# A change to a kernel

A Trainium2 kernel in raw Bass. Each change is traced through the code before it is run; then its result is given, and at the end why.

## The inputs

From the reference program:

~~~python
kernel_name = 'mk_seq_postln_d1_jaxref_r8_ee2948'
_drawn_inputs = setup_inputs
def setup_inputs(seed: int=0):
    np.random.seed(seed)
    _w = jnp.asarray
    def _L0_attn_setup():
        import jax, jax.numpy as jnp
        import numpy as np
        D_MODEL = 128
        N_HEADS = 16
        SEQ_LEN = 256
        BATCH = 4
        D_HEAD = D_MODEL // N_HEADS
        key = jax.random.key(seed)
        ks = jax.random.split(key, 5)
        s = 1.0 / np.sqrt(D_MODEL)
        x = jax.random.normal(ks[0], (BATCH, SEQ_LEN, D_MODEL), dtype=jnp.float32)
        W_qkv = jax.random.uniform(ks[1], (3 * D_MODEL, D_MODEL), jnp.float32, -s, s)
        b_qkv = jax.random.uniform(ks[2], (3 * D_MODEL,), jnp.float32, -s, s)
        W_o = jax.random.uniform(ks[3], (D_MODEL, D_MODEL), jnp.float32, -s, s)
        b_o = jax.random.uniform(ks[4], (D_MODEL,), jnp.float32, -s, s)
        return {'x': x, 'W_qkv': W_qkv, 'b_qkv': b_qkv, 'W_o': W_o, 'b_o': b_o}
    _L0_attn_in = _L0_attn_setup()
    def _L0_ffn_setup():
        import jax, jax.numpy as jnp
        import numpy as np
        B, T, D = (2, 256, 128)
        DCD = 512
        RET = 128
        NEXP = 512
        NKEYS = 64
        H = 4
        KPH = 8
        key = jax.random.key(seed)
        ks = jax.random.split(key, 10)
        s = lambda k, shape, scale: jax.random.normal(k, shape, jnp.float32) * scale
        return {'hidden_states': jax.random.normal(ks[0], (B, T, D), jnp.float32), 'Wg': s(ks[1], (D, DCD), 0.02), 'bg': jnp.zeros((DCD,), jnp.float32), 'Wu': s(ks[2], (D, DCD), 0.02), 'bu': jnp.zeros((DCD,), jnp.float32), 'Wd': s(ks[3], (DCD, D), 0.02), 'bd': jnp.zeros((D,), jnp.float32), 'Wq': s(ks[4], (D, RET * H), 0.02), 'keys': s(ks[5], (H, NKEYS, 2, RET // 2), 0.02), 'down_embed': s(ks[6], (NEXP, D), 0.02), 'up_embed': s(ks[7], (NEXP, D), 0.02)}
    _L0_ffn_in = _L0_ffn_setup()
    _d = {'L0_attn_x': _L0_attn_in['x'], 'L0_attn_W_qkv': _L0_attn_in['W_qkv'], 'L0_attn_b_qkv': _L0_attn_in['b_qkv'], 'L0_attn_W_o': _L0_attn_in['W_o'], 'L0_attn_b_o': _L0_attn_in['b_o'], 'L0_ffn_Wg': _L0_ffn_in['Wg'], 'L0_ffn_bg': _L0_ffn_in['bg'], 'L0_ffn_Wu': _L0_ffn_in['Wu'], 'L0_ffn_bu': _L0_ffn_in['bu'], 'L0_ffn_Wd': _L0_ffn_in['Wd'], 'L0_ffn_bd': _L0_ffn_in['bd'], 'L0_ffn_Wq': _L0_ffn_in['Wq'], 'L0_ffn_keys': _L0_ffn_in['keys'], 'L0_ffn_down_embed': _L0_ffn_in['down_embed'], 'L0_ffn_up_embed': _L0_ffn_in['up_embed']}
    _x0 = _d['L0_attn_x']
    _d['L0_attn_x'] = jax.random.normal(jax.random.fold_in(jax.random.key(seed), 1), (4, 1024, 128), dtype=_x0.dtype)
    del _x0
    return _d
def setup_inputs(seed=0):
    import zlib
    import numpy as np
    out = dict(_drawn_inputs(seed))
    spreads = {'L0_ffn_bg': (0.0, 0.8), 'L0_ffn_bu': (0.0, 0.8), 'L0_ffn_bd': (0.0, 0.1)}
    factors = {'L0_ffn_Wg': 4.416,
     'L0_ffn_Wu': 4.35,
     'L0_ffn_Wd': 3.949,
     'L0_ffn_Wq': 8.0,
     'L0_ffn_keys': 8.0,
     'L0_ffn_down_embed': 7.049,
     'L0_ffn_up_embed': 7.42}
    for name, (base, spread) in spreads.items():
        noise = np.random.default_rng([zlib.crc32(name.encode()), seed]).standard_normal(out[name].shape)
        drawn = base * np.exp(spread * noise) if base else spread * noise
        out[name] = jnp.asarray(drawn.astype(out[name].dtype))
    for name, factor in factors.items():
        out[name] = (out[name] * factor).astype(out[name].dtype)
    return out
~~~

## The kernel

This version passes the check below. Parts that the changes do not touch are left out, as marked.

~~~python
from contextlib import ExitStack
import concourse.bass as bass
from concourse import mybir
F32 = mybir.dt.float32
BF16 = mybir.dt.bfloat16
U32 = mybir.dt.uint32
ALU = mybir.AluOpType
ACT = mybir.ActivationFunctionType
AX = mybir.AxisListType
P = 128
BATCH, SEQ, D = 4, 1024, 128
HEADS, DH = 16, 8
TOKENS = BATCH * SEQ
TILES = TOKENS // P
CHUNK = 512
CHUNKS = TOKENS // CHUNK
TPC = CHUNK // P
HG = 4
GH = HEADS // HG
GROUPS = BATCH * HG
PARTS = 3
SPLIT_ROWS = PARTS * PARTS * DH
M_ROW = SPLIT_ROWS
VW = DH + 1
# ... lines 25 to 32 left out
SM_SCALE = float(DH) ** -0.5
# ... lines 34 to 37 left out
for _half, _tiles in ((0, (0, 1)), (0, (2, 3)), (1, (0, 1)), (1, (2, 3)), (1, (4, 5)), (1, (6, 7))):
    _at, _off = [], 0
    for _j in _tiles:
        _q0 = max(P * _j, CHUNK * _half)
        _w = CHUNK * (_half + 1) - _q0
# ... lines 43 to 49 left out
DIAG_UNITS = [k for k, (h, at, w) in enumerate(UNITS) if at[0][0] >= 4 * h]
SPG = NU * GH
MPG = len(DIAG_UNITS) * GH
MAXC = []
for _i in range(SEQ // P - 1, -1, -1):
    _end = P * (_i + 1)
    for _part, (_c0, _c1) in enumerate([(0, CHUNK), (CHUNK, _end)] if _end > CHUNK else [(0, _end)]):
        for _hh in range(GH):
            MAXC.append((_i, _part, _hh, _c0, _c1))
CPG = len(MAXC)
AHEAD = 20
GROUP_ORDER = "psxxxpxxsxxsxsxpxspxxsxxpxxxspxxssxxsxpxsxxxsxpxxxsxspsxxsxpxxsxsxxsxpxxsxpxsxsxsxsx"
CARRIED = 4
# ... lines 63 to 68 stand in the diff
M_STEPS = 6
NCAND = 2 * KPH + 2 * (KPH - 2)
PE_ORDER = ("out3-1 hid1+1 sim3+1 sum+2 mix0 exp0+1 hid2+1 hid3+1 exp1+1 exp2+1 mix1 out0 out1 mix2 exp3+1 "
             "turn+2 mix3 sim0+2 out2 sim1+2 hid0+2 sim2+2").split()
# ... lines 73 to 78 left out
def step_of(word):
    name = word.rstrip("+-0123456789")
    rest = word[len(name):]
    at = next((i for i, ch in enumerate(rest) if ch in "+-"), len(rest))
    return name, int(rest[:at]) if at else None, int(rest[at:]) if at < len(rest) else 0
# ... lines 84 to 102 left out
    return sum(item[0] == "up" for item in RING_ITEMS[:n + 1])
def wait_alone(eng, signal, value, done):
    if not isinstance(value, int):
        value = eng.to_reg(value)
# ... lines 107 to 113 stand in the diff
    r_scr = nc.dram_tensor("r_scr", [BATCH, P, P], F32).ap()
    with ExitStack() as ctx:
        def sb(name, shape, dt=F32):
            return ctx.enter_context(nc.sbuf_tensor(name, shape, dt))
        def sem(name):
            return ctx.enter_context(nc.semaphore(name))
        ps = ctx.enter_context(nc.psum_tensor("ps", [P, 8, 512], F32))
# ... lines 121 to 133 left out
        bo_col = sb("bo_col", [P, 1])
# ... lines 135 to 137 left out
        x_loaded = [sem(f"x_loaded{u}") for u in range(2)]
# ... lines 139 to 145 left out
        xT_ready = sem("xT_ready")
        xT_read = sem("xT_read")
        qk_ready = sem("qk_ready")
        v_ready = sem("v_ready")
        q_read = sem("q_read")
        v_read = sem("v_read")
        r_made = sem("r_made")
        p2_made = sem("p2_made")
        p3_made = sem("p3_made")
        qk_stored = [sem(f"qk_stored{u}") for u in range(2)]
        p3_stored = [sem(f"p3_stored{u}") for u in range(2)]
        pads_made = sem("pads_made")
        xop_loaded = [sem(f"xop_loaded{u}") for u in range(2)]
        sop_loaded = [sem(f"sop_loaded{u}") for u in range(2)]
        mrow_loaded = [sem(f"mrow_loaded{u}") for u in range(2)]
        mx_ready = sem("mx_ready")
        mx_read = sem("mx_read")
        m_chain = sem("m_chain")
        m_stored = sem("m_stored")
        v_staged = sem("v_staged")
        s_ready = sem("s_ready")
# ... lines 167 to 169 left out
        o_read = sem("o_read")
        o_stored = [sem(f"o_stored{h}") for h in range(2)]
        xb_made = sem("xb_made")
# ... lines 173 to 210 left out
        x_chunks = x.rearrange("b (h t p) d -> (b h) p t d", h=SEQ // CHUNK, p=P)
        out_chunks = out.rearrange("b (h t p) d -> (b h) p t d", h=SEQ // CHUNK, p=P)
        xbT = sb("xbT", [P, CHUNKS, CHUNK])
        dn = sb("dn", [P, BATCH, P])
        attO = sb("attO", [P, 2, CHUNK])
        rcpB = sb("rcpB", [P, 2, CHUNK])
        Os = sb("Os", [P, 2, CHUNK])
        def load_dens(eng, b):
            for g in range(HG):
                src = o_scr[b * HG + g].rearrange("(h r) t -> h r t", r=32)[:, DH, :].rearrange("h (k t) -> h k t", t=P)
                eng.dma_start(dn[32 * g:32 * g + 32, b, :], src).then_inc(dn_loaded, 16)
        def load_att(eng, c):
            b, u = divmod(c, 2)
            rows = o_scr[b * HG:(b + 1) * HG].rearrange("g (h r) t -> (g h) r t", r=32)
            eng.dma_start(attO[:, u, :], rows[:, 0:DH, CHUNK * u:CHUNK * (u + 1)]).then_inc(att_loaded[u], 16)
            each = r_scr[b].rearrange("(h k) t -> h (k t)", k=SEQ // P)[:, CHUNK * u:CHUNK * (u + 1)]
# ... lines 227 to 233 stand in the diff
            return q_scr[bass.ds(b * HG, HG), :, s, :, CHUNK * u:CHUNK * (u + 1)].rearrange("n h d t -> (n h) d t")
        def k_part(b, u, s):
            return k_scr[bass.ds(b * HG, HG), :, s, :, CHUNK * u:CHUNK * (u + 1)].rearrange("n h d t -> (n h) d t")
# ... lines 237 to 254 stand in the diff
            wqkv_nat = sa("wqkv_nat", [P, 3, P])
            wo_nat = sa("wo_nat", [P, P])
            down_nat = sa("down_nat", [P, FC, D])
            wq_nat = sa("wq_nat", [P, F])
# ... lines 259 to 261 left out
            xin = sa("xin", [P, 2, TPC, D])
            xT = sa("xT", [P, 2, CHUNK])
            qf = sa("qf", [P, 2, 2, CHUNK])
            rf = sa("rf", [P, 2, 2, CHUNK])
            with nc.Block() as block:
                @block.sync
                def _(sp):
                    for signal in (*qk_stored, v_ready, p3_made, s_ready, *o_stored, o_read):
                        sp.sem_inc(signal, ONE)
                    sp.dma_start(down_nat[:], down.rearrange("(c p) d -> p c d", p=P)).then_inc(prep_loaded, 16)
                    sp.dma_start(wq_nat[:], Wq).then_inc(prep_loaded, 16)
                    sp.dma_start(wo_nat[:], W_o).then_inc(prep_loaded, 16)
                    sp.wait_ge(kbd_zeroed, 1)
                    for p in range(2):
                        for h in range(RH):
# ... lines 277 to 281 left out
                    sp.dma_start(Wd_sb[:], Wd.rearrange("(c p) d -> p c d", p=P)).then_inc(wts_loaded, 16)
                    sp.dma_start(up_sb[:], up.rearrange("(c p) d -> p c d", p=P)).then_inc(wts_loaded, 16)
                    for i, bias in enumerate((bg, bu)):
                        sp.dma_start(bgu[:, i, :], bias.rearrange("(c p) -> p c", p=P),
# ... lines 286 to 292 stand in the diff
                        sp.wait_ge(p3_stored[u], 32)
                    sp.wait_ge(pads_made, 2)
                    load_parts(sp, Qx[:, 0], Kx[:, 0], bass.ds(0, 1), xop_loaded[0])
                    sp.wait_ge(wts_loaded, 16 * 7)
                @block.gpsimd
                def _(pool):
                    pool.memset(ident[:], 0.0).then_inc(consts_made, 1)
                    pool.wait_ge(consts_made, 1)
                    pool.affine_select(out=ident[:], in_=ident[:], compare_op=ALU.not_equal, fill=1.0, base=0,
                                       pattern=[[1, P]], channel_multiplier=-1).then_inc(consts_made, 1)
                    pool.memset(kbdT[:], 0.0).then_inc(kbd_zeroed, 1)
                    pool.memset(vaug[:], 1.0).then_inc(consts_made, 1)
                    pool.memset(mhalf[:], -0.5)
# ... lines 306 to 328 stand in the diff
                    bqkv = b_qkv.rearrange("(w p) -> p w", w=3)
                    act.dma_start(bqk[:], bqkv[:, 0:2], allow_slow_non_contiguous=True).then_inc(wqkv_loaded, 16)
                    act.dma_start(bo_col[:], b_o.rearrange("(p o) -> p o", o=1),
                                  allow_slow_non_contiguous=True).then_inc(wqkv_loaded, 16)
                    act.dma_start(bv_row[:], b_qkv.rearrange("(w d) -> w d", w=3)[2:3, :].broadcast_to([P, D])).then_inc(wqkv_loaded, 16)
                    for u in range(2):
                        act.dma_start(xin[:, u, :, :], x_chunks[u]).then_inc(x_loaded[u], 16)
                    def turned_weights(n, bank, dst):
                        act.wait_ge(wT_ready, n)
                        src = ps[:, bank, 0:dst.free_size()]
                        if len(dst.shape) == 3:
                            src = src.rearrange("p (a b) -> p a b", b=P)
                        act.activation(dst, src, ACT.Copy).then_inc(wT_read, 1)
# ... lines 342 to 367 stand in the diff
                @block.tensor
                def _(pe):
                    pe.wait_ge(consts_made, 2)
                    pe.wait_ge(wqkv_loaded, 64)
                    for w in range(3):
                        mm = pe.transpose(ps[:, 0, P * w:P * (w + 1)], wqkv_nat[:, w, :], ident[:])
                    mm.then_inc(wT_ready, 1)
                    pe.wait_ge(wT_read, 1)
                    def turn(b, u):
                        n = 2 * b + u
                        pe.wait_ge(x_loaded[u], 16 * b + 16)
                        pe.wait_ge(xT_read, n + 1)
                        for t in range(TPC):
                            mm = pe.transpose(ps[:, u, P * t:P * (t + 1)], xin[:, u, t, :], ident[:])
                        mm.then_inc(xT_ready, 1)
                    def project(b, u):
                        n = 2 * b + u
                        pe.wait_ge(xT_read, n + 1 + FREE)
                        for w in range(2):
                            pe.wait_ge(q_read, 2 * n + w + 1)
                            pe.matmul(ps[:, 2 + 2 * w + u, :], WqkvT[:, w, :], xT[:, u, :],
                                      start=True, stop=True).then_inc(qk_ready, 1)
                        pe.wait_ge(v_read, n + 1)
                        for t in range(TPC):
                            mm = pe.matmul(ps[:, 6 + u, P * t:P * (t + 1)], xT[:, u, P * t:P * (t + 1)],
# ... lines 393 to 399 stand in the diff
                        project(b, 1)
                    turn(BATCH - 1, 1)
                    project(BATCH - 1, 0)
                    project(BATCH - 1, 1)
                    pe.wait_ge(xT_read, 2 * BATCH + FREE)
                    pe.wait_ge(q_read, 4 * BATCH + 2 * FREE)
                    pe.wait_ge(prep_loaded, 16 * 11)
                    pe.wait_ge(consts_made, 4)
                    pe.matmul(ps[:, 1, 0:P], wo_nat[:], center[:], start=True, stop=True).then_inc(wT_ready, 1)
                    for bank, blocks in ((2, [down_nat[:, c, :] for c in range(4)]),
                                         (3, [wq_nat[:, P * c:P * (c + 1)] for c in range(4)]),
                                         (4, [kbdT[:, c, :] for c in range(4)])):
                        for c in range(4):
                            mm = pe.transpose(ps[:, bank, P * c:P * (c + 1)], blocks[c], ident[:])
                        mm.then_inc(wT_ready, 1)
                    pe.wait_ge(wT_read, 5)
                    for c in range(4):
                        mm = pe.matmul(ps[:, 5, P * c:P * (c + 1)], WqT[:, c, :], kbd[:, c, :], start=True, stop=True)
                    mm.then_inc(wT_ready, 1)
                @block.vector
                def _(dve):
                    dve.sem_inc(xT_read, FREE)
                    dve.sem_inc(v_read, FREE)
                    dve.memset(Qx[:], 0.0).then_inc(pads_made, 1)
                    dve.wait_ge(consts_made, 3)
                    dve.wait_ge(wqkv_loaded, 64)
# ... lines 426 to 432 stand in the diff
                    def split(b, u):
# ... lines 434 to 454 stand in the diff
                    split(BATCH - 1, 0)
                    split(BATCH - 1, 1)
        with ExitStack() as phase:
            def sa(name, shape, dt=F32):
                return phase.enter_context(nc.sbuf_tensor(name, shape, dt))
            probs = sa("probs", [P, 2, GH, 2 * CHUNK])
            Vg = sa("Vg", [P, 2, SEQ // P, GH, VW])
            tri = sa("tri", [P, CHUNK])
            junk = sa("junk", [P, 4, CHUNK], BF16)
            mx = sa("mx", [P, GH, SEQ // P, 2])
            mm_ = sa("rowmax", [P, 32])
            mr = sa("mr", [P, 32])
            msp = sa("msp", [P, PARTS * 32], BF16)
            mT = sa("mT", [P, PARTS * 32], BF16)
            with nc.Block() as block:
                @block.sync
                def _(sp):
                    def m_rows(g, u, reg):
# ... lines 473 to 475 left out
                        src = m_scr[reg].rearrange("n (b c) (s r) -> b (n s) c r", b=4, s=PARTS)
                        for blk in range(4):
                            dst = Qa[M_ROW:M_ROW + PARTS, u, :, :].rearrange(
                                "s h (i b r) -> s b (h i) r", b=4, r=32)[:, blk]
                            sp.dma_start(dst, src[blk]).then_inc(mrow_loaded[u], 16)
                    load_parts(sp, Qx[:, 1], Kx[:, 1], bass.ds(1, 1), xop_loaded[1])
# ... lines 482 to 489 stand in the diff
                        sp.wait_ge(qk_stored[u], STORES * 16 * BATCH + 32 + ONE)
                        sp.wait_ge(p3_stored[u], 32 * (BATCH - 1))
                    m_rows(0, 0, bass.ds(0, 1))
                    def store_o(n, half):
                        sp.wait_ge(o_read, 2 * n + half + 1 + ONE)
                        sp.dma_start(o_scr[bass.ds(n, 1), :, CHUNK * half:CHUNK * (half + 1)].rearrange(
                            "n p t -> (n p) t"), Os[:, half, :]).then_inc(o_stored[half], 16)
                    def load_next_max(n, u):
                        sp.wait_ge(mx_read, CPG * (n - 1))
                        load_parts(sp, Qx[:, u], Kx[:, u], bass.ds(n, 1), xop_loaded[u])
                    def group(n, u, ahead):
                        sp.wait_ge(s_ready, SPG * n + ONE)
                        load_parts(sp, Qa[:, 1 - u], Ka[:, 1 - u], bass.ds(n + 1, 1), sop_loaded[1 - u])
# ... lines 503 to 505 left out
                        m_rows(n + 1, 1 - u, bass.ds(n + 1, 1))
                        store_o(n, 1)
                    load_next_max(2, 0)
                    with sp.Fori(0, GROUPS // 2 - 2) as i:
                        for u in range(2):
                            group(2 * i + u, u, True)
                    group(GROUPS - 4, 0, True)
                    group(GROUPS - 3, 1, False)
                    group(GROUPS - 2, 0, False)
                    for half in range(2):
                        sp.wait_ge(o_stored[half], 16 * HG * (BATCH - 1) + ONE)
                    for b in range(BATCH - 1):
                        load_dens(sp, b)
                    store_o(GROUPS - 1, 0)
                    sp.wait_ge(rcp_made, 1)
                    sp.dma_start(r_scr[0:BATCH - 1].rearrange("b p t -> p b t"),
                                 dn[:, 0:BATCH - 1, :]).then_inc(rcp_stored, 16)
# ... lines 523 to 525 left out
                    store_o(GROUPS - 1, 1)
                @block.gpsimd
                def _(pool):
                    pool.memset(tri[:], 0.0).then_inc(consts_made, 1)
                    pool.wait_ge(consts_made, 5)
                    pool.affine_select(out=tri[:, CHUNK - P:CHUNK], in_=tri[:, CHUNK - P:CHUNK], compare_op=ALU.is_ge,
# ... lines 532 to 534 left out
                    def group(n):
                        for r, k in enumerate(DIAG_UNITS):
                            step = UNITS[k][1][1][3]
                            for hh in range(GH):
                                wait_alone(pool, exp_done, SPG * n + GH * k + hh + 1 + FREE, pads_made)
# ... lines 540 to 542 left out
                    with pool.Fori(0, GROUPS) as n:
                        group(n)
                @block.scalar
                def _(act):
                    act.sem_inc(exp_done, FREE)
                    def copy_out(n, half):
                        act.wait_ge(pv_done, PPG * n + (HALF_PIECES if half == 0 else PPG) + PV_START)
                        act.wait_ge(o_stored[half], 16 * n + ONE)
                        act.activation(Os[:, half, :], ps[:, O_BANK, :], ACT.Copy).then_inc(o_read, 1)
                    def group(n):
                        for e in range(SPG):
                            k, hh = divmod(e, GH)
# ... lines 555 to 557 left out
                            if e == COPY_AT[1] and not isinstance(n, int):
# ... lines 559 to 561 left out
                            act.wait_ge(s_ready, SPG * n + e + 1 + ONE)
                            bank = S_BANK + 2 * (e % 2)
                            act.activation(probs[:, k % 2, hh, 0:width],
                                           ps[:, bank:bank + 2, :].rearrange("p a c -> p (a c)")[:, 0:width],
                                           ACT.Exp, scale=SM_SCALE).then_inc(exp_done, 1)
                    group(0)
                    with act.Fori(1, GROUPS) as n:
                        group(n)
                    copy_out(GROUPS - 1, 1)
                @block.tensor
                def _(pe):
                    pe.sem_inc(pv_done, PV_START)
                    def max_chunk(base, f, u, load):
                        i, part, hh, c0, c1 = MAXC[f]
                        if f == 0:
                            pe.wait_ge(xop_loaded[u], load)
                        if not (isinstance(base, int) and base + f < X_SLOTS):
                            pe.wait_ge(mx_read, base + f + 1 - X_SLOTS)
                        pe.matmul(ps[:, X_BANK + f % X_SLOTS, 0:c1 - c0], Qx[:, u, hh, P * i:P * (i + 1)],
                                  Kx[:, u, hh, c0:c1], start=True, stop=True).then_inc(mx_ready, 1)
                    def products(n, u, r):
                        k, place = PIECES[r]
                        half, tiles, width = UNITS[k]
                        if r == 0:
                            pe.wait_ge(o_read, 2 * n + ONE)
                            pe.wait_ge(v_staged, n + 3)
                        if r == HALF_PIECES:
                            pe.wait_ge(o_read, 2 * n + 1 + ONE)
                        if place == 0 and k in DIAG_UNITS:
                            pe.wait_ge(masked, MPG * n + GH * (DIAG_UNITS.index(k) + 1))
                        elif place == 0:
                            pe.wait_ge(exp_done, SPG * n + GH * (k + 1) + FREE)
                        j, q0, w, off = tiles[place]
                        for hh in range(GH):
                            mm = pe.matmul(ps[32 * hh:32 * hh + VW, O_BANK, q0 - CHUNK * half:q0 - CHUNK * half + w],
                                           Vg[:, u, j, hh, :], probs[:, k % 2, hh, off:off + w],
                                           start=(j == 0), stop=(j == 4 * half + 3), skip_group_check=True)
                        mm.then_inc(pv_done, 1)
# ... lines 600 to 606 stand in the diff
                            bank = S_BANK + 2 * (e % 2) + off // CHUNK
                            mm = pe.matmul(ps[:, bank, off % CHUNK:off % CHUNK + w], Ka[:, u, hh, P * j:P * (j + 1)],
# ... lines 609 to 617 stand in the diff
                            if step == "s":
                                scores(n, u, e, turn + 1)
                                e += 1
                            elif step == "p":
                                if r >= CARRIED:
                                    products(n, u, r - CARRIED)
                                elif not isinstance(n, int) or n > 0:
                                    products(n - 1, 1 - u, PPG - CARRIED + r)
                                r += 1
                            else:
# ... lines 628 to 634 stand in the diff
                    with pe.Fori(0, GROUPS // 2 - 2) as i:
                        for u in range(2):
                            group(2 * i + 2 + u, u, i + 1, 0)
                    group(GROUPS - 2, 0, GROUPS // 2 - 1, 1)
                    group(GROUPS - 1, 1, GROUPS // 2 - 1, 2)
                    for r in range(PPG - CARRIED, PPG):
                        products(GROUPS - 1, 1, r)
                @block.vector
                def _(dve):
                    dve.memset(ps[:, O_BANK, :], 0.0).then_inc(v_staged, 1)
                    dve.memset(mx[:], -BIG).then_inc(v_staged, 1)
                    dve.tensor_copy(Vg[:, 0, :, :, :], vaug[:, 0, :, :, :]).then_inc(v_staged, 1)
                    dve.wait_ge(v_staged, 3)
                    dve.wait_ge(pads_made, 3)
                    def max_chunk(base, f):
                        i, part, hh, c0, c1 = MAXC[f]
                        w = c1 - c0
                        src = ps[:, X_BANK + f % X_SLOTS, 0:w]
                        if c1 == P * (i + 1):
                            wait_alone(dve, mx_ready, base + f + 1, pads_made)
                        else:
                            dve.wait_ge(mx_ready, base + f + 1)
                        if c1 == P * (i + 1):
                            dve.tensor_tensor_reduce(out=junk[:, f % 4, 0:w], in0=src, in1=tri[:, CHUNK - w:CHUNK], scale=1.0,
                                                     scalar=-BIG, op0=ALU.add, op1=ALU.max,
                                                     accum_out=mx[:, hh, i, 1:2]).then_inc(mx_read, 1)
                        else:
                            dve.tensor_reduce(mx[:, hh, i, 0:1], src, AX.X, ALU.max).then_inc(mx_read, 1)
                    def split_max(g):
                        c = M_STEPS * g
                        dve.wait_ge(mx_read, CPG * (g + 1))
                        dve.tensor_tensor(mm_[:].rearrange("p (h i) -> p h i", h=GH), mx[:, :, :, 0], mx[:, :, :, 1],
# ... lines 667 to 679 left out
                    for f in range(CPG):
                        max_chunk(0, f)
                    split_max(0)
                    for f in range(AHEAD):
                        max_chunk(CPG, f)
                    def group(n, u, last):
                        for f in range(CPG):
                            if f == 12 and last < 2:
                                dve.wait_ge(pv_done, PPG * n + PV_START)
                                dve.tensor_copy(Vg[:, 1 - u, :, :, :], vaug[:, bass.ds(n + 1, 1), :, :, :].rearrange(
                                    "p n j h d -> p (n j) h d")).then_inc(v_staged, 1)
                            if f + AHEAD < CPG and last < 2:
                                max_chunk(CPG * (n + 1), f + AHEAD)
                            elif f + AHEAD >= CPG and last < 1:
                                max_chunk(CPG * (n + 2), f + AHEAD - CPG)
                            if f + AHEAD == CPG - 1 and last < 2:
                                split_max(n + 1)
                    with dve.Fori(0, GROUPS // 2 - 1) as i:
                        for u in range(2):
                            group(2 * i + u, u, 0)
                    group(GROUPS - 2, 0, 1)
                    group(GROUPS - 1, 1, 2)
# ... lines 702 to 708 left out
                    dve.wait_ge(dn_loaded, 16 * HG * (BATCH - 1))
                    dve.reciprocal(dn[:, 0:BATCH - 1, :], dn[:, 0:BATCH - 1, :]).then_inc(rcp_made, 1)
        operands.close()
        with ExitStack() as phase:
            def sa(name, shape, dt=F32):
                return phase.enter_context(nc.sbuf_tensor(name, shape, dt))
            attnT = sa("attnT", [P, 2, CHUNK])
# ... lines 716 to 721 left out
            x1T = sa("x1T", [P, 2, CHUNK])
            x1bT = sa("x1bT", [P, 3, CHUNK])
# ... lines 724 to 734 left out
            gate = sa("gate", [P, FC, CHUNK])
            h = sa("h", [P, 2, FC, CHUNK])
            sG = sa("sG", [P, 2, FC, CHUNK])
# ... lines 738 to 740 left out
            TURN, RING_BANK, AT, OUT, E_BANK = 0, 1, 4, 5, 6
            LAST = CHUNKS - 1
            def ring(item):
                return ps[:, RING_BANK + RING_AT[item] % RING, :]
            def tiles(t):
                return slice(P * t, P * (t + 1))
            with nc.Block() as block:
                @block.sync
                def _(sp):
                    for half in range(2):
                        sp.wait_ge(o_stored[half], 16 * GROUPS + ONE)
                    load_dens(sp, BATCH - 1)
                    sp.wait_ge(rcp_made, 2)
                    sp.dma_start(r_scr[BATCH - 1], dn[:, BATCH - 1, :]).then_inc(rcp_stored, 16)
# ... lines 755 to 767 left out
                def _(pool):
# ... lines 769 to 794 left out
                    def below_first(c, p):
                        these = slice(PRH * p, PRH * (p + 1))
# ... lines 797 to 814 left out
                def _(act):
                    act.activation(eps_col[:], mhalf[:, 0:1], ACT.Copy, bias=EPS, scale=0.0).then_inc(consts_made, 1)
                    def spread(c, bank, which, made, done, var):
                        act.wait_ge(made, c + 1 if which == 0 else TPC * (c + 1))
                        for t in range(TPC):
                            if t >= 2 or c > 0:
                                act.wait_ge(done, TPC * c + t - 1)
                            act.activation(squares[:, t % 2, :], ps[:, bank, tiles(t)], ACT.Square, scale=float(D) ** -0.5,
                                           accum_out=ss[:, which, c % 2, t:t + 1]).then_inc(done, 1)
                        act.wait_ge(done, TPC * (c + 1))
                        act.activation(veps[:, which, c % 2, :], ss[:, which, c % 2, :], ACT.Identity,
                                       bias=eps_col[:, 0:1]).then_inc(var, 1)
# ... lines 827 to 830 left out
                    def x1_turned(c):
# ... lines 832 to 836 left out
                        act.activation(x1T[:, c % 2, :], ps[:, TURN, :], ACT.Copy).then_inc(x1T_copied, 1)
                        act.activation(x1bT[:, c % 3, :], ps[:, TURN, :], ACT.Identity,
                                       bias=bd_col[:, 0:1]).then_inc(x1T_copied, 1)
# ... lines 840 to 845 left out
                    def exps(c, g):
# ... lines 847 to 849 left out
                        for hd in range(g % 2 * 2, g % 2 * 2 + 2):
# ... lines 851 to 854 left out
                            act.activation(ps[:, E_BANK + k % 2, :], S[:, t, hd, :], ACT.Exp,
                                           bias=nb[:, c % 2, j:j + 1]).then_inc(e_ready, 1)
                    def exps8(c, p):
                        these = slice(PRH * p, PRH * (p + 1))
                        act.wait_ge(d8_ready, 2 * c + p + 1)
                        act.activation(D8[:, these, :], D8[:, these, :], ACT.Exp).then_inc(et_ready, 1)
                    def logs(c, p):
                        these = slice(PRH * p, PRH * (p + 1))
                        act.wait_ge(den_ready, 2 * c + p + 1)
                        act.activation(lnd[:, these], den[:, these], ACT.Ln).then_inc(ln_ready, 1)
                    def gates(c, f):
# ... lines 866 to 868 left out
                        act.activation(gate[:, f, :], ring(("gate", c, f)), ACT.Silu,
                                       bias=bgu[:, 0, f:f + 1]).then_inc(ring_act, 1)
# ... lines 871 to 885 left out
                def _(pe):
# ... lines 887 to 892 left out
                    def first_sum(c):
                        pe.wait_ge(attnT_ready, c + 1)
                        if c == 0:
                            pe.wait_ge(xb_made, CHUNKS)
                        if c > 0:
                            pe.wait_ge(x1T_copied, 2 * c)
                        for t in range(TPC):
                            pe.matmul(ps[:, TURN, tiles(t)], attnT[:, c % 2, tiles(t)], WoC[:], start=True, stop=False)
                            mm = pe.matmul(ps[:, TURN, tiles(t)], xbT[:, c, tiles(t)], center[:], start=False, stop=True)
                        mm.then_inc(y_ready, 1)
                    def x1_turn(c):
                        pe.wait_ge(x1_ready, c + 1)
                        for t in range(TPC):
                            mm = pe.transpose(ps[:, TURN, tiles(t)], x1[:, t, :], ident[:])
# ... lines 907 to 923 left out
                    def combine(c, t):
# ... lines 925 to 929 left out
                        for e in range(FC):
                            mm = pe.transpose(ps[:, AT, tiles(e)], A[:, t, 0, tiles(e)], ident[:])
                        mm.then_inc(at_ready, 1)
                    def output(c, t):
# ... lines 934 to 938 left out
                        dst = ps[:, OUT, tiles(t)]
                        pe.matmul(dst, x1bT[:, c % 3, tiles(t)], center[:], start=True, stop=False)
                        for f in range(FC):
                            pe.matmul(dst, h[:, c % 2, f, tiles(t)], Wd_sb[:, f, :], start=False, stop=False)
                        for e in range(FC):
                            mm = pe.matmul(dst, Wt[:, t, e, :], up_sb[:, e, :], start=False, stop=(e == FC - 1))
                        mm.then_inc(out_ready, 1)
                    pe.wait_ge(wsum_made, 4)
                    steps = {"sim": sims, "mix": combine, "out": output, "hid": hidden, "exp": experts, "sum": first_sum,
                             "turn": x1_turn}
# ... lines 949 to 951 left out
                def _(dve):
                    def normalise(c):
# ... lines 954 to 956 left out
                        if c == 1:
                            dve.wait_ge(dn_loaded, 16 * HG * BATCH)
                            dve.reciprocal(dn[:, BATCH - 1, :], dn[:, BATCH - 1, :]).then_inc(rcp_made, 1)
                        dve.tensor_tensor(x1[:], ps[:, TURN, :].rearrange("p (t d) -> p t d", t=TPC),
                                          rstd[:, 0, c % 2, :].unsqueeze(2).broadcast_to([P, TPC, D]),
                                          ALU.mult).then_inc(x1_ready, 1)
                    def finish(c):
# ... lines 964 to 966 left out
                        dve.tensor_tensor(fin[:, c % 2], ps[:, OUT, :].rearrange("p (t d) -> p t d", t=TPC),
# ... lines 968 to 974 left out
                    def candidates(c, p):
                        these = slice(PRH * p, PRH * (p + 1))
# ... lines 977 to 989 left out
                    def dens(c, p):
                        these = slice(PRH * p, PRH * (p + 1))
                        dve.wait_ge(et_ready, 2 * c + p + 1)
                        dve.tensor_reduce(den[:, these], D8[:, these, :], AX.X, ALU.add).then_inc(den_ready, 1)
                    def shifts(c, p):
                        these = slice(PRH * p, PRH * (p + 1))
# ... lines 996 to 998 left out
                    def masks(c, g):
# ... lines 1000 to 1003 left out
                        for hd in range(g % 2 * 2, g % 2 * 2 + 2):
                            k = TPC * RH * c + RH * t + hd
                            j = RH * t + hd
                            bank = ps[:, E_BANK + k % 2, 0:NEXP - 1]
# ... lines 1008 to 1016 left out
                    def weights(c, t):
# ... lines 1018 to 1022 left out
                        dve.tensor_tensor(Wt[:, t], ps[:, AT, :].rearrange("p (e t) -> p e t", e=FC),
# ... lines 1024 to 1059 left out
~~~

## The check

Each version is built for the chip and then run in the instruction-level simulator with its race detector on. The run must end, and the outputs must be finite and agree with the reference within bounds. A version can fail by a data race, a semaphore race, a deadlock, NaN or inf, wrong values, a read of memory that it has not written, or a refusal by the build. The simulator fills memory that was never written with NaN and refuses most reads of bytes that still belong to an earlier tile.

## Change 1, to the kernel above

~~~diff
--- before.py
+++ after.py
@@ -63,6 +63,8 @@
 COPY_AT = (12, 4)
 X_SLOTS = 3
 FREE = 2
+QS = 4
+LOADS = 8
 ONE = 1
 S_BANK, O_BANK, X_BANK = 0, 4, 5
 PV_START = 4
@@ -107,7 +109,7 @@
     eng.wait_ge(done, 1)
     eng.wait_ge(signal, value)
 def build(nc, x, W_qkv, b_qkv, W_o, b_o, Wg, bg, Wu, bu, Wd, bd, Wq, keys, down, up, out):
-    q_scr = nc.dram_tensor("q_scr", [GROUPS, GH, 5, DH, SEQ], BF16).ap()
+    q_scr = nc.dram_tensor("q_scr", [GROUPS, GH, PARTS, DH, SEQ], BF16).ap()
     k_scr = nc.dram_tensor("k_scr", [GROUPS, GH, PARTS, DH, SEQ], BF16).ap()
     m_scr = nc.dram_tensor("m_scr", [GROUPS, P, PARTS * 32], BF16).ap()
     o_scr = nc.dram_tensor("o_scr", [GROUPS, P, SEQ], F32).ap()
@@ -227,7 +229,7 @@
             eng.dma_start(rcpB[:, u, :], each.unsqueeze(1).broadcast_to([HEADS, DH, CHUNK])).then_inc(att_loaded[u], 16)
         operands = ctx.enter_context(ExitStack())
         vaug = operands.enter_context(nc.sbuf_tensor("vaug", [P, GROUPS, SEQ // P, GH, VW], F32))
-        qs = operands.enter_context(nc.sbuf_tensor("qs", [P, 2, 2, PARTS, CHUNK], BF16))
+        qs = operands.enter_context(nc.sbuf_tensor("qs", [P, QS, 2, PARTS, CHUNK], BF16))
         Qx, Kx, Qa, Ka = [operands.enter_context(nc.sbuf_tensor(name, [P, 2, GH, SEQ], BF16))
                           for name in ("Qx", "Kx", "Qa", "Ka")]
         def q_part(b, u, s):
@@ -237,18 +239,20 @@
         def load_parts(eng, qdst, kdst, g, done):
             rows = PARTS * DH
             for r in range(PARTS):
-                src = q_scr[g, :, r:r + PARTS, :, :].rearrange("n h s d t -> (n s d) h t")
-                eng.dma_start(qdst[rows * r:rows * (r + 1), :, :], src).then_inc(done, 16)
+                for at, parts in ((0, slice(r, PARTS)), (PARTS - r, slice(0, r))):
+                    if parts.stop > parts.start:
+                        n = DH * (parts.stop - parts.start)
+                        eng.dma_start(qdst[rows * r + DH * at:rows * r + DH * at + n, :, :], q_scr[g, :, parts, :, :].rearrange(
+                            "n h s d t -> (n s d) h t")).then_inc(done, 16)
                 eng.dma_start(kdst[rows * r:rows * (r + 1), :, :],
                               k_scr[g].rearrange("n h s d t -> (n s d) h t")).then_inc(done, 16)
-        STORES = 6
+        STORES = 4
         def store_parts(sp, b):
             for u in range(2):
                 sp.wait_ge(p2_made, 4 * b + 2 * u + 2)
-                for s in (0, 1, 3, 4):
-                    sp.dma_start(q_part(b, u, s), qs[:, u, 0, s % PARTS, :]).then_inc(qk_stored[u], 16)
                 for s in (0, 1):
-                    sp.dma_start(k_part(b, u, s), qs[:, u, 1, s, :]).then_inc(qk_stored[u], 16)
+                    sp.dma_start(q_part(b, u, s), qs[:, (2 * b + u) % QS, 0, s, :]).then_inc(qk_stored[u], 16)
+                    sp.dma_start(k_part(b, u, s), qs[:, (2 * b + u) % QS, 1, s, :]).then_inc(qk_stored[u], 16)
         with ExitStack() as phase:
             def sa(name, shape, dt=F32):
                 return phase.enter_context(nc.sbuf_tensor(name, shape, dt))
@@ -286,7 +290,7 @@
                                      allow_slow_non_contiguous=True).then_inc(wts_loaded, 16)
                     sp.dma_start(bd_col[:], bd.rearrange("(p o) -> p o", o=1),
                                  allow_slow_non_contiguous=True).then_inc(wts_loaded, 16)
-                    with sp.Fori(0, BATCH - 1) as b:
+                    for b in range(BATCH - 1):
                         store_parts(sp, b)
                     for u in range(2):
                         sp.wait_ge(qk_stored[u], STORES * 16 + ONE)
@@ -306,23 +310,19 @@
                     pool.wait_ge(consts_made, 2)
                     pool.tensor_scalar(center[:], ident[:], -1.0 / D, None, ALU.add).then_inc(consts_made, 1)
                     pool.memset(Kx[:], 0.0).then_inc(pads_made, 1)
-                    def third_parts(b, store=True):
+                    for b in range(BATCH):
                         for u in range(2):
-                            if not isinstance(b, int) or b > 0:
-                                pool.wait_ge(p3_stored[u], 32 * b)
+                            n = 2 * b + u
+                            if b > 1:
+                                pool.wait_ge(p3_stored[u], 32 * (b - 1))
                             for w in range(2):
-                                pool.wait_ge(p2_made, 4 * b + 2 * u + w + 1)
-                                pool.tensor_tensor(qs[:, u, w, 2, :], rf[:, u, w, :], qs[:, u, w, 1, :],
+                                pool.wait_ge(p2_made, 2 * n + w + 1)
+                                pool.tensor_tensor(qs[:, n % QS, w, 2, :], rf[:, u, w, :], qs[:, n % QS, w, 1, :],
                                                    ALU.subtract).then_inc(p3_made, 1)
-                            if not store:
-                                continue
-                            pool.wait_ge(p3_made, 4 * b + 2 * u + 2 + ONE)
-                            pool.dma_start(q_part(b, u, 2), qs[:, u, 0, 2, :]).then_inc(p3_stored[u], 16)
-                            pool.dma_start(k_part(b, u, 2), qs[:, u, 1, 2, :]).then_inc(p3_stored[u], 16)
-                    third_parts(0)
-                    with pool.Fori(1, BATCH - 1) as b:
-                        third_parts(b)
-                    third_parts(BATCH - 1, store=False)
+                            if b < BATCH - 1:
+                                pool.wait_ge(p3_made, 2 * n + 2 + ONE)
+                                pool.dma_start(q_part(b, u, 2), qs[:, n % QS, 0, 2, :]).then_inc(p3_stored[u], 16)
+                                pool.dma_start(k_part(b, u, 2), qs[:, n % QS, 1, 2, :]).then_inc(p3_stored[u], 16)
                 @block.scalar
                 def _(act):
                     act.dma_start(wqkv_nat[:], W_qkv.rearrange("(c p) d -> p c d", p=P)).then_inc(wqkv_loaded, 16)
@@ -342,26 +342,24 @@
                     turned_weights(1, 0, WqkvT[:, :, :])
                     act.wait_ge(wqkv_loaded, 64)
                     act.sem_inc(q_read, 2 * FREE)
-                    def first_parts(b, more):
+                    for b in range(BATCH):
                         for u in range(2):
-                            if more:
-                                act.wait_ge(xT_ready, 2 * b + u + 1)
-                                act.dma_start(xin[:, u, :, :], x_chunks[bass.ds(2 * b + u + 2, 1)].rearrange(
-                                    "c p t d -> (c p) t d")).then_inc(x_loaded[u], 16)
-                            act.wait_ge(xT_read, 2 * b + u + 1 + FREE)
-                            act.activation(xbT[:, 2 * b + u, :] if isinstance(b, int) else
-                                           xbT[:, bass.ds(2 * b + u, 1), :].rearrange("p c t -> p (c t)"),
-                                           xT[:, u, :], ACT.Identity, bias=bo_col[:, 0:1]).then_inc(xb_made, 1)
-                            act.wait_ge(qk_stored[u], STORES * 16 * b + ONE)
+                            n = 2 * b + u
+                            if b < BATCH - 1:
+                                act.wait_ge(xT_ready, n + 1)
+                                act.dma_start(xin[:, u, :, :], x_chunks[n + 2]).then_inc(x_loaded[u], 16)
+                            act.wait_ge(xT_read, n + 1 + FREE)
+                            act.activation(xbT[:, n, :], xT[:, u, :], ACT.Identity, bias=bo_col[:, 0:1]).then_inc(xb_made, 1)
+                            if b > 1:
+                                act.wait_ge(qk_stored[u], STORES * 16 * (b - 1) + ONE)
                             for w in range(2):
-                                act.wait_ge(qk_ready, 4 * b + 2 * u + w + 1)
+                                act.wait_ge(qk_ready, 2 * n + w + 1)
+                                if b > 0:
+                                    act.wait_ge(r_made, 2 * (n - 2) + w + 1)
                                 act.activation(qf[:, u, w, :], ps[:, 2 + 2 * w + u, :], ACT.Identity,
                                                bias=bqk[:, w:w + 1])
-                                act.activation(qs[:, u, w, 0, :], ps[:, 2 + 2 * w + u, :], ACT.Identity,
+                                act.activation(qs[:, n % QS, w, 0, :], ps[:, 2 + 2 * w + u, :], ACT.Identity,
                                                bias=bqk[:, w:w + 1]).then_inc(q_read, 1)
-                    with act.Fori(0, BATCH - 1) as b:
-                        first_parts(b, True)
-                    first_parts(BATCH - 1, False)
                     for n, (bank, dst) in enumerate(((1, WoC[:, :]), (2, downT[:, :]), (3, WqT[:, :, :]),
                                                      (4, kbd[:, :, :]), (5, Wsim[:, :, :]))):
                         turned_weights(n + 2, bank, dst)
@@ -393,7 +391,7 @@
                                            WqkvT[:, 2, :], start=True, stop=True)
                         mm.then_inc(v_ready, 1)
                     turn(0, 0)
-                    with pe.Fori(0, BATCH - 1) as b:
+                    for b in range(BATCH - 1):
                         turn(b, 1)
                         project(b, 0)
                         turn(b + 1, 0)
@@ -426,7 +424,7 @@
                     def copy_turned(b, u):
                         n = 2 * b + u
                         dve.wait_ge(xT_ready, n + 1)
-                        if not isinstance(b, int) or b > 0:
+                        if b > 0:
                             dve.wait_ge(v_ready, n - 1 + ONE)
                             dve.wait_ge(xb_made, n - 1)
                         dve.tensor_copy(xT[:, u, :], ps[:, u, :]).then_inc(xT_read, 1)
@@ -434,21 +432,22 @@
                         n = 2 * b + u
                         for w in range(2):
                             dve.wait_ge(q_read, 2 * n + w + 1 + 2 * FREE)
-                            dve.wait_ge(p3_made, 4 * b + ONE)
-                            dve.tensor_tensor(rf[:, u, w, :], qf[:, u, w, :], qs[:, u, w, 0, :],
+                            if b > 0:
+                                dve.wait_ge(p3_made, 2 * (n - 2) + w + 1 + ONE)
+                            dve.tensor_tensor(rf[:, u, w, :], qf[:, u, w, :], qs[:, n % QS, w, 0, :],
                                               ALU.subtract).then_inc(r_made, 1)
                             dve.wait_ge(r_made, 2 * n + w + 1)
-                            dve.tensor_copy(qs[:, u, w, 1, :], rf[:, u, w, :]).then_inc(p2_made, 1)
+                            dve.tensor_copy(qs[:, n % QS, w, 1, :], rf[:, u, w, :]).then_inc(p2_made, 1)
                         dve.wait_ge(v_ready, n + 1 + ONE)
                         for t in range(TPC):
-                            dst = vaug[:, bass.ds(b * HG, HG), TPC * u + t, :, 0:DH]
+                            dst = vaug[:, b * HG:(b + 1) * HG, TPC * u + t, :, 0:DH]
                             last = dve.tensor_tensor(dst, ps[:, 6 + u, P * t:P * (t + 1)].rearrange(
                                 "p (g h d) -> p g h d", g=HG, d=DH), bv_row[:].rearrange(
                                 "p (g h d) -> p g h d", g=HG, d=DH), ALU.add)
                         last.then_inc(v_read, 1)
                     copy_turned(0, 0)
                     copy_turned(0, 1)
-                    with dve.Fori(0, BATCH - 1) as b:
+                    for b in range(BATCH - 1):
                         for u in range(2):
                             split(b, u)
                             copy_turned(b + 1, u)
@@ -482,8 +481,8 @@
                     store_parts(sp, BATCH - 1)
                     for u in range(2):
                         sp.wait_ge(p3_made, 4 * (BATCH - 1) + 2 * u + 2 + ONE)
-                        sp.dma_start(q_part(BATCH - 1, u, 2), qs[:, u, 0, 2, :]).then_inc(qk_stored[u], 16)
-                        sp.dma_start(k_part(BATCH - 1, u, 2), qs[:, u, 1, 2, :]).then_inc(qk_stored[u], 16)
+                        sp.dma_start(q_part(BATCH - 1, u, 2), qs[:, (2 * BATCH - 2 + u) % QS, 0, 2, :]).then_inc(qk_stored[u], 16)
+                        sp.dma_start(k_part(BATCH - 1, u, 2), qs[:, (2 * BATCH - 2 + u) % QS, 1, 2, :]).then_inc(qk_stored[u], 16)
                     sp.wait_ge(pads_made, 5)
                     load_parts(sp, Qa[:, 0], Ka[:, 0], bass.ds(0, 1), sop_loaded[0])
                     for u in range(2):
@@ -600,7 +599,7 @@
                     def scores(n, u, e, load):
                         k, hh = divmod(e, GH)
                         if e == 0:
-                            pe.wait_ge(sop_loaded[u], 6 * 16 * load)
+                            pe.wait_ge(sop_loaded[u], LOADS * 16 * load)
                             pe.wait_ge(mrow_loaded[u], 4 * 16 * load)
                         pe.wait_ge(exp_done, SPG * n + e + 1)
                         for j, q0, w, off in UNITS[k][1]:
@@ -609,9 +608,9 @@
                                            Qa[:, u, hh, q0:q0 + w], start=True, stop=True)
                         mm.then_inc(s_ready, 1)
                     for f in range(CPG):
-                        max_chunk(0, f, 0, 6 * 16)
+                        max_chunk(0, f, 0, LOADS * 16)
                     for f in range(AHEAD):
-                        max_chunk(CPG, f, 1, 6 * 16)
+                        max_chunk(CPG, f, 1, LOADS * 16)
                     def group(n, u, turn, last):
                         e = f = r = 0
                         for step in GROUP_ORDER:
@@ -628,7 +627,7 @@
                                 if f + AHEAD < CPG and last < 2:
                                     max_chunk(CPG * (n + 1), f + AHEAD, 1 - u, 0)
                                 elif f + AHEAD >= CPG and last < 1:
-                                    max_chunk(CPG * (n + 2), f + AHEAD - CPG, u, 6 * 16 * (turn + 2))
+                                    max_chunk(CPG * (n + 2), f + AHEAD - CPG, u, LOADS * 16 * (turn + 2))
                                 f += 1
                     group(0, 0, 0, 0)
                     group(1, 1, 0, 0)
~~~

### Trace

1. The diff in order.
   - Constants `QS = 4` and `LOADS = 8` are added.
   - `q_scr` shrinks from 5 to `PARTS` = 3 parts.
   - `qs` grows from 2 to 4 slots.
   - `load_parts` splits each q load in a rotation into up to two DMAs.
   - `STORES` goes from 6 to 4, and `store_parts` reads slot `(2*b+u) % QS`.
   - SP, Activation, PE and DVE loops over `b` become Python loops, and the Pool helper becomes one too.
   - Pool's wait on `p3_stored[u]` moves from `32*b` to `32*(b-1)`, only for `b > 1`.
   - Activation's wait on `qk_stored[u]` moves from `STORES*16*b` to `STORES*16*(b-1)`, only for `b > 1`; a wait on `r_made` is added.
   - DVE's wait on `p3_made` becomes `2*(n-2)+w+1+ONE` for `b > 0`.
   - The last batch's third-part stores use the new slot index.
   - PE's `sop_loaded` and `xop_loaded` thresholds use `LOADS`.

2. Does `load_parts` still fill the same rows? r=0: the slice 0:3 goes to rows 0..23 and the empty slice is skipped; with k that is 2 DMAs. r=1: parts 1:3 go to rows 24..39, part 0 to rows 40..47, plus k: 3. r=2: part 2 goes to rows 48..55, parts 0:2 to rows 56..71, plus k: 3. The total is 8 = `LOADS`, and the part order (0,1,2),(1,2,0),(2,0,1) is what the five-slot scratch gave. Indices into `q_scr` reach part 2 at most, inside 3. All printed thresholds carry `LOADS * 16`. Closed.

3. Are the store counts right? Per b and u: q and k for s = 0, 1 make 4 DMAs, so 64, matching `STORES * 16`. The last wait in the second block, `STORES * 16 * BATCH + 32 + ONE` = 289, is 4*64 + 2*16 + 1, the full total. Counts agree.

4. Space: `qs` goes from 12288 to 24576 bytes per partition. In the second phase the printed tensors come to 18432 + 65536 + 24576 for the operands, 30720 for `xbT`, `dn`, `attO`, `rcpB`, `Os`, and about 42112 for the phase: 181376. The SBUF page of the Trainium skill gives about 208 KiB usable. The remaining weight tensors are in lines left out, so no exact total can be formed; about 31,400 bytes remain for them. Nothing printed shows an overflow.

5. Do `qf` and `rf` keep their reuse guarded? They still have two slots. At b=1, u=0 (n=2), w=0, Activation waits `r_made >= 1`, the subtraction of n=0, w=0, which read `qf[:,0,0]`. At n=7, w=1 it waits for 12, the count after n=5. DVE at n=2, w=0 waits `p3_made >= 1 + ONE`, so Pool has read `rf[:,0,0]`; Pool had itself waited for `p2_made`, so the DVE copy out of `rf` is finished too. `r_made` and `p3_made` each come from one compute engine. Closed.

6. Does anything write `qs` before its use under the slot name? n=0..3 take slots 0..3; n=4..7 take 0..3 again. Part 0 comes from Activation (`q_read`), part 1 from DVE (`p2_made`), part 2 from Pool (`p3_made`). The last batch has n=6, 7, slots 2, 3, and both `store_parts(sp, 3)` and the third-part stores compute the same slots. Writer and reader agree.

7. Reuse of a `qs` slot against the stores. At b=0 and b=1 Activation has no wait on `qk_stored` any more. At b=2, u=0 it executes `act.wait_ge(qk_stored[u], STORES * 16 * (b - 1) + ONE)`, i.e. >= 65, meant as "batch 0 is stored". Which increments can exist by then?

8. SP runs `store_parts(sp, 0)`, waiting only for `p2_made`, and then `store_parts(sp, 1)`, waiting for `p2_made >= 6` at u=0. Does `p2_made >= 6` imply that the batch 0 stores have completed? It comes from DVE at n=2, which needs `q_read` of n=2, hence Activation's n=2 copies, which need `qk_ready`, `r_made` and `xT_read`. None of these depends on a store. So the four batch 1 DMAs on `qk_stored[0]` can be in flight beside the four of batch 0.

9. In the version before, Activation waited `STORES * 16 * b + ONE` ahead of batch b, so batch 1's `p2_made` came after all of batch 0's increments, and each threshold named one set of DMAs. That chain is gone. The DMA page of the Trainium skill says completion is not FIFO per issuing engine, and that two DMAs in flight sharing one semaphore can let a wait pass early because the later one's engine completions fill the count. With up to 128 increments available, 64 of them may include batch 1's while a batch 0 store still reads slot 0.

10. Could the single SP queue settle it? The same page denies that descriptors or completions across the 16 engines are ordered. Activation's wait at b=2 is therefore a wait that different increments can meet. The consequence is a write of `qs[:, 0, w, 0, :]` under an unfinished store.

11. Pool shows the same shape. At b=0 and b=1 it issues two DMAs each on `p3_stored[0]`, with no wait between the batches; the first wait is at b=2 for `32 * 1`. 64 increments may be pending, and 32 can be a mixture. At b=3 the threshold 64 similarly meets batch 2's DMAs.

12. SP's own `sp.wait_ge(qk_stored[u], STORES * 16 + ONE)` ahead of loading group 0 now sits after three batches of issues, without the chain that used to separate them. So it too may be met by batches 1 or 2, while the load reads batch 0's part of `q_scr`. The waits for complete totals in the second block stay sound.

13. Deadlock: Activation at b=2 needs batch 0 stores, which SP issues after `p2_made` 2 and 4, already reached. `x_loaded` reloads still follow `xT_ready`. No cycle appears.

14. Weighing: layout, counts and compute hand-offs close. What remains is the partial-count waits on `qk_stored` and `p3_stored`, where two batches now share a semaphore in flight. This is visible on every schedule to a detector that follows increments; the `qs` overwrite it permits is only possible. The forecast is a semaphore race, first at Activation's or Pool's b=2 wait.

Verdict before the run: it fails with a semaphore race (chance of passing: 9 in 100).

### Result

The version failed with a semaphore race.

~~~text
SemaphoreRace: DVE (I-482) waits for semaphore $112 v_ready >= 2, which can be met by SP (I-54) (incremented it to 1), PE (I-333) (incremented it to 2) and also by PE (I-333) (incremented it to 2), PE (I-349) (incremented it to 3): on hardware the wait may pass after either.
~~~

## Trying a fix

The message gives `v_ready >= 2` two pairs: SP's preset (to 1) with PE I-333 (to 2), or PE I-333 with PE I-349, whose 3 includes the preset. SP increments `v_ready` before `p3_made`. Formerly `dve.wait_ge(p3_made, 4 * b + ONE)` ran at `b = 0`, where only SP could satisfy it, so the preset preceded DVE's `v_ready` wait. The new `if b > 0:` removed that. PE reaches `project(0, 1)` without needing `split(0, 0)`. DVE therefore needs its preset wait back, which also cleans its later `p3_made` waits. Steps 7 to 12 name a separate slip: partial counts on `qk_stored` and `p3_stored`. Ordering each batch's stores after the previous batch's increments, at SP and Pool, mends every such wait while Activation and DVE still run ahead.

~~~diff
--- before.py
+++ after.py
@@ -251,4 +251,6 @@
             for u in range(2):
                 sp.wait_ge(p2_made, 4 * b + 2 * u + 2)
+                if b > 0:
+                    sp.wait_ge(qk_stored[u], STORES * 16 * b + ONE)
                 for s in (0, 1):
                     sp.dma_start(q_part(b, u, s), qs[:, (2 * b + u) % QS, 0, s, :]).then_inc(qk_stored[u], 16)
@@ -322,4 +324,6 @@
                             if b < BATCH - 1:
                                 pool.wait_ge(p3_made, 2 * n + 2 + ONE)
+                                if b > 0:
+                                    pool.wait_ge(p3_stored[u], 32 * b)
                                 pool.dma_start(q_part(b, u, 2), qs[:, n % QS, 0, 2, :]).then_inc(p3_stored[u], 16)
                                 pool.dma_start(k_part(b, u, 2), qs[:, n % QS, 1, 2, :]).then_inc(p3_stored[u], 16)
@@ -433,6 +437,5 @@
                         for w in range(2):
                             dve.wait_ge(q_read, 2 * n + w + 1 + 2 * FREE)
-                            if b > 0:
-                                dve.wait_ge(p3_made, 2 * (n - 2) + w + 1 + ONE)
+                            dve.wait_ge(p3_made, max(0, 2 * (n - 2) + w + 1) + ONE)
                             dve.tensor_tensor(rf[:, u, w, :], qf[:, u, w, :], qs[:, n % QS, w, 0, :],
                                               ALU.subtract).then_inc(r_made, 1)
~~~

At `b = 0` the DVE threshold is 1, which SP supplies before Pool can increment, so both presets are ordered. Before batch `b`, SP waits for `64 * b + 1` and Pool for `32 * b`, exactly the totals issued so far; later increments follow the counted ones. The waits add no cycle, since the stores they name are already issued. Buffers, slots and counts stay unchanged. Left-out lines carry the remaining risk. Chance of passing: 86 in 100.

The patched version passed the check.

The run confirms the patch as a whole, in the simulator only: it was not run on a chip. The `max(0, ...)` line restores the order of SP's preset at DVE and cures the reported fault. The waits ahead of the stores at SP and Pool make the partial counts exact, but give up two batches of stores in flight on one semaphore. No run tested those two hunks alone, so their need rests on the code. No further place shows.

## Why change 1 failed

The rule that decides the case: a wait for a count must name one set of increments, and an uncounted increment is safe only when ordered after the wait or after the counted ones, or when it cannot stand in for a counted one. The message applies it to `v_ready`. Before the change, the unconditional first-trip wait on `p3_made` protected DVE's wait.

For this pair only the checker objects: SP adds just 1, so 2 always contains a PE increment, and the Trainium skill's TensorE page has matmuls complete in program order. SP's increment stands in the first loop of its stream, behind no wait, so a late one only delays. Chip behaviour: not run.

The trace in hindsight. The trace reached the outcome by a wrong cause: it blamed `qk_stored` and `p3_stored` and never tested `v_ready`.

Step 5 is false in "Closed", which rests on "`r_made` and `p3_made` each come from one compute engine": those words leave out SP, which also adds 1 to `p3_made`, and the new `if b > 0:` removed the first-trip wait on it. Step 14 is false in "first at Activation's or Pool's b=2 wait", since the report names DVE's wait, and in "compute hand-offs close", since the PE to DVE hand-off is the one reported.

The other counts hold (8 loads, 64, 289, 181376). The DMA mixing of steps 8 to 12 stands by the code and the Trainium skill's DMA page, likely harmful, though no run reported it. The patched version lacks it: each batch's stores wait for the previous batch's on the same semaphore. Step 4 rested on left-out tensors.

To carry over. When a change drops a wait on an initial `sem_inc`, list that semaphore and every other one that the same engine raised before it. Check that each wait counting such an initial increment is still ordered after it, or that no other increment can stand in for it.
